# A change to a kernel

A Trainium2 kernel in Tile. Each change is traced through the code before it is run; then its result is given, and at the end why.

## The inputs

From the reference program:

~~~python
kernel_name = 'mk_gnn_resnorm_d4_gnn_r8_44db38'
~~~

The reference program's inputs, by name, type and shape:

~~~text
x: float32 [6250, 128]
src: int32 [100000]
dst: int32 [100000]
edge_attr_128: float32 [100000, 128]
edge_type_3: int32 [100000]
edge_weight: float32 [100000]
L0_gnn_u: float32 [64, 128]
L0_gnn_W0: float32 [128, 384]
L0_gnn_b0: float32 [128]
L0_gnn_W1: float32 [128, 128]
L0_gnn_b1: float32 [128]
L0_gnn_W2: float32 [128, 128]
L0_gnn_b2: float32 [128]
L0_gnn_g0: float32 [128]
L0_gnn_bt0: float32 [128]
L0_gnn_g1: float32 [128]
L0_gnn_bt1: float32 [128]
L0_gnn_g2: float32 [128]
L0_gnn_bt2: float32 [128]
L1_gnn_W: float32 [128, 128]
L1_gnn_b: float32 [128]
L2_gnn_Wmsg: float32 [3, 256, 128]
L2_gnn_bmsg: float32 [3, 128]
L2_gnn_Wupd: float32 [256, 128]
L2_gnn_bupd: float32 [128]
L2_gnn_gamma: float32 [128]
L2_gnn_beta: float32 [128]
L3_gnn_W: float32 [128, 128]
L3_gnn_b: float32 [128]
L3_gnn_gamma: float32 [128]
L3_gnn_beta: float32 [128]
~~~

## The kernel

This version passes the check below. Parts that the changes do not touch are left out, as marked.

~~~python
import math
from contextlib import ExitStack
import concourse.bass as bass
import concourse.tile as tile
from concourse import mybir
from concourse._compat import with_exitstack
from concourse.masks import make_identity
F32 = mybir.dt.float32
F16 = mybir.dt.float16
BF16 = mybir.dt.bfloat16
I32 = mybir.dt.int32
AF = mybir.ActivationFunctionType
OP = mybir.AluOpType
AX = mybir.AxisListType
N, E, D = 6250, 100000, 128
NW = 49
NP = NW * 128
NB = 13
CH = E // 128
ET = E - CH * 128
UN = 11
# ... lines 22 to 28 stand in the diff
X1, X2, X3 = 3840, 2304, 2816
TW = 640.0
# ... lines 31 to 36 stand in the diff
    q = min(max(q, 0.0), 1.0)
    return N * q * q + sg * 2.0 * N * q * math.sqrt(q * (1.0 - q) / E)
def window(c0, c1, sg=6.0, pad=3):
    lo = int(math.floor(quant(128.0 * c0 / E, -sg))) - pad
    hi = int(math.ceil(quant(128.0 * c1 / E, sg))) + pad + 1
    return max(lo, 0), min(hi, NP)
WIN = [window(c, c + 1) for c in range(NCH)]
WINB = [window(CB * b, CB * b + CB, 5.0) for b in range(NBD)]
def cols(x, k):
    return min(512, x - 512 * k)
def blocks(x):
    return (x + 511) // 512
def pairs(x, k):
    r = []
    for b in range(NBD):
        x0, x1 = max(WINB[b][0], 512 * k), min(WINB[b][1], 512 * k + 512, x)
        if x0 < x1:
            r.append((b, x0, x1))
    return r
# ... lines 56 to 62 stand in the diff
    return 128 * (r + 1) <= n - 4.5 * math.sqrt(n)
def ready_band(ratio, r):
    for b in range(NBD):
        if need(E / N * 128.0 * ratio * (b + 1) / NBD, r):
            return b
    return NBD - 1
LEVB = [ready_band(1.0, r) for r in range(NLEV)]
LEV48 = 15
LEVB48 = [ready_band(106.0 / 128.0, r) for r in range(LEV48)]
GROUPS = [([0], 0), ([1], 0), ([2, 3], 0), ([4, 5, 6], 0), (list(range(8)), 1), ([7, 8, 9, 10], 0),
          (list(range(11, NLEV)), 0), (list(range(8, LEV48)), 1)]
SPILL = (("six", 1, I32), ("yix", 1, I32), ("dh", 1, F16), ("dl", 1, F32), ("wt", 1, F32), ("sta", 5, F16))
class Gnn:
    def __init__(self, ctx, tc, a, out):
        self.ctx, self.tc, self.nc, self.a, self.out = ctx, tc, tc.nc, a, out
        self.const = ctx.enter_context(tc.tile_pool(name="const", bufs=1))
        self.dram = ctx.enter_context(tc.tile_pool(name="dram", bufs=1, space=bass.MemoryType.DRAM))
    def setup(self):
        nc, tc, a = self.nc, self.tc, self.a
        c = self.const
        self.ident = c.tile([128, 128], F32, name="ident")
        make_identity(nc, self.ident)
        self.ones = c.tile([1, 128], F32, name="ones")
        nc.vector.memset(self.ones, 1.0)
        ws = ExitStack()
        wt = ws.enter_context(tc.tile_pool(name="wtmp", bufs=1))
        def load(name, src, shape, pool=c):
            t = pool.tile(shape, F32, name=name)
            nc.scalar.dma_start(t, src)
            return t
        def col(name, src):
            return load(name, src.rearrange("(d o) -> d o", o=1), [128, 1])
        def row(name, src):
            return load(name, src.rearrange("(o d) -> o d", o=1), [1, 128])
        def brow(name, src):
            return load(name, bass.AP(tensor=src.tensor, offset=src.offset, ap=[[0, 128], [1, 128]]), [128, 128])
        w0 = load("w0", a["L0_gnn_W0"], [128, 384], wt)
        w1 = load("w1", a["L0_gnn_W1"], [128, 128], wt)
        w2 = load("w2", a["L0_gnn_W2"], [128, 128], wt)
# ... lines 102 to 116 left out
        with tc.tile_pool(name="wps", bufs=2, space=bass.MemoryType.PSUM) as ps:
# ... lines 118 to 123 left out
            self.w0a = tr("w0a", w0[:, 0:128])
            self.w0b = tr("w0b", w0[:, 128:256])
            w0c = tr("w0c", w0[:, 256:384], wt)
            self.w12 = [tr("w1t", w1), tr("w2t", w2)]
# ... lines 128 to 135 left out
            for t in range(3):
                for k, dst in ((0, self.m2[:, t, :]), (1, self.p2[:, 1 + t, :])):
# ... lines 138 to 140 left out
                    nc.scalar.copy(dst, p)
# ... lines 142 to 170 left out
    def transpose_block(self, ps, wk, b, bufs=2, x=None):
# ... lines 172 to 181 left out
    def bcast(self, p, col, b):
        for j in range(min(4, NW - 4 * b)):
            self.nc.tensor.transpose(p[:, 128 * j:128 * j + 128],
                                     col[:, 4 * b + j:4 * b + j + 1].to_broadcast([128, 128]), self.ident)
    def bn_fold(self, wk, h, g, bt):
# ... lines 187 to 192 left out
        sc = wk.tile([128, 2], F32, name="bnc")
        nc.vector.tensor_scalar(sc[:, 0:1], mv[:, 1:2], EPS, None, op0=OP.add)
        nc.scalar.activation(sc[:, 0:1], sc[:, 0:1], AF.Sqrt)
        nc.vector.reciprocal(sc[:, 0:1], sc[:, 0:1])
        nc.vector.tensor_mul(sc[:, 0:1], sc[:, 0:1], g)
        nc.vector.tensor_mul(sc[:, 1:2], mv[:, 0:1], sc[:, 0:1])
        nc.vector.tensor_sub(sc[:, 1:2], bt, sc[:, 1:2])
        return sc
    def ln(self, wk, dst, y, k):
# ... lines 202 to 212 left out
        for j in range(k):
            nc.vector.tensor_scalar(dst[:, j, :], y[:, j, :], mv[:, j, 0:1], r[:, j:j + 1], op0=OP.subtract, op1=OP.mult)
    def rows_ap(self, d, b, k):
        return d[512 * b:512 * b + 128 * k].rearrange("(j p) d -> p j d", p=128)
    def stats_block(self, wk, b):
# ... lines 218 to 223 left out
        nc.vector.tensor_mul(f4[:, :, 0:3], st[:, :, 1:4], st[:, :, 5:6].to_broadcast([128, k, 3]))
# ... lines 225 to 236 left out
    def node_l0(self, vt, done, h=None, xsrc=None):
        nc, tc = self.nc, self.tc
        with tc.tile_pool(name="n0p", bufs=2, space=bass.MemoryType.PSUM) as ps, tc.tile_pool(name="n0w", bufs=2) as wk, \
# ... lines 240 to 250 left out
            for l in range(2):
                sc = self.bn_fold(wk, h, self.l0g[l], self.l0t[l])
                ws = wk.tile([128, 128], F32, name="n0ws", bufs=1)
                nc.vector.tensor_scalar(ws, self.w12[l], sc[:, 0:1], None, op0=OP.mult)
                p = ps.tile([128, 512], F32, name="n0")
                nc.tensor.matmul(p[:, 0:1], self.w12[l], sc[:, 1:2], start=True, stop=True)
# ... lines 257 to 264 left out
            sc = self.bn_fold(wk, h, self.l0g[2], self.l0t[2])
            self.finish_bn(ps, wk, h, sc, done, xsrc)
    def finish_bn(self, ps, wk, h, sc, done, xsrc=None):
        nc = self.nc
        dg = wk.tile([128, 128], F32, name="fbd", bufs=1)
        nc.vector.tensor_scalar(dg, self.ident, sc[:, 0:1], None, op0=OP.mult)
        p = ps.tile([128, 512], F32, name="fbp")
        nc.tensor.transpose(p[0:1, 0:128], sc[:, 1:2], self.ident)
# ... lines 273 to 286 left out
    def node_l1(self, ps, wk, b, agg, sc):
# ... lines 288 to 293 left out
        for j in range(k):
            nc.scalar.activation(y[:, j, :], q[:, j, :], AF.Copy, scale=self.st[:, 4 * b + j, sc:sc + 1])
# ... lines 296 to 306 left out
    def node_l2(self, ps, wk, b, agg, sc):
# ... lines 308 to 313 left out
        for j in range(k):
            nc.scalar.activation(y[:, j, :], q[:, j, :], AF.Copy, scale=self.st[:, 4 * b + j, sc:sc + 1])
        with tc.issue_after(last.ins):
# ... lines 317 to 322 left out
            for j in range(k):
                s = slice(128 * j, 128 * j + 128)
                p = ps.tile([128, 4, 128], F32, name="n2a")
                nc.tensor.matmul(p, xt[:, s], self.p2, start=True, stop=False, skip_group_check=True)
                nc.tensor.matmul(p[:, 0, :], ft[:, s], self.b2, start=False, stop=True, skip_group_check=True)
# ... lines 328 to 332 left out
        gb = self.l2gam[:, None, :].to_broadcast([128, k, 128])
        bb = self.l2bet[:, None, :].to_broadcast([128, k, 128])
# ... lines 335 to 340 left out
    def store_x3(self, z, b, k, d):
        nc = self.nc
        for j in range(k):
            nc.scalar.activation(z[:, j, :], self.xn[:, 4 * b + j, :], AF.Copy, scale=self.st[:, 4 * b + j, 6:7])
# ... lines 345 to 357 left out
    def finish_l3(self, h):
        nc, tc = self.nc, self.tc
        with tc.tile_pool(name="f3p", bufs=2, space=bass.MemoryType.PSUM) as ps, tc.tile_pool(name="f3w", bufs=2) as wk:
            sc = self.bn_fold(wk, h, self.l3g, self.l3t)
            def done(ps, wk, b, k):
                if b < NB - 1:
                    nc.sync.dma_start(self.rows_ap(self.out, b, k), self.xn[:, 4 * b:4 * b + k, :])
                else:
                    nc.sync.dma_start(self.out[512 * b:N], self.xn[0:N - 512 * b, 4 * b, :])
            self.finish_bn(ps, wk, h, sc, done)
    def token(self, i):
        self.tok.append(i.ins)
    def pace(self, i):
        k = int(self.npace * PACE)
        self.npace += 1
        if k < len(self.tok):
            self.tc.add_manual_dep(i.ins, self.tok[k].name, NOSYNC, reason="pace")
    def check(self, wk, v, bound, op):
        nc = self.nc
        p, f = v.shape
        t = wk.tile([128, 128], F32, name="ck")
        if isinstance(bound, float):
            nc.vector.tensor_scalar(t[:p, :f], v, bound, None, op0=op)
        else:
            nc.vector.tensor_tensor(t[:p, :f], v, bound, op=op)
        nc.vector.tensor_reduce(self.bad[:p, self.nbad:self.nbad + 1], t[:p, :f], axis=AX.X, op=OP.max)
        self.nbad += 1
    def front(self, sc):
        nc, tc, a, c = self.nc, self.tc, self.a, self.fc
        ident = self.ident
        self.idh = sc.tile([128, 128], F16, name="idh")
        nc.vector.tensor_copy(self.idh, ident)
        pi = c.tile([128, 3], I32, name="pi")
        nc.gpsimd.iota(pi[:, 0:1], pattern=[[0, 1]], base=0, channel_multiplier=1)
        nc.vector.tensor_scalar(pi[:, 1:2], pi[:, 0:1], 4, None, op0=OP.arith_shift_right)
        nc.vector.tensor_scalar(pi[:, 2:3], pi[:, 0:1], 15, None, op0=OP.bitwise_and)
        pf = c.tile([128, 3], F32, name="pf")
# ... lines 395 to 403 stand in the diff
        nc.vector.tensor_copy(self.iop, self.io[:, :, None].to_broadcast([128, 648, 2]))
        self.iof = c.tile([128, 176], F32, name="iof")
        nc.vector.tensor_copy(self.iof, self.io[:, 0:176])
        self.U = sc.tile([128, 128], F16, name="U")
        nc.vector.tensor_scalar(self.U, self.io[:, 0:128], pf[:, 0:1], None, op0=OP.is_gt)
        self.sel = sc.tile([128, 67], F16, name="sel")
        nc.vector.memset(self.sel, 0.0)
        nc.vector.memset(self.sel[:, 33:34], 1.0)
        self.ones16 = c.tile([128, 1], F16, name="ones16")
        nc.vector.memset(self.ones16, 1.0)
        self.ones32 = c.tile([128, 1], F32, name="ones32")
        nc.vector.memset(self.ones32, 1.0)
        self.zero16 = c.tile([128, 512], F16, name="zero16")
        nc.vector.memset(self.zero16, 0.0)
        self.wsb = sc.tile([NW, 1], F32, name="wsb")
        nc.vector.tensor_scalar(self.wsb, pf[0:NW, 0:1], float(LROW), None, op0=OP.mult)
        self.lst = self.dram.tile([NW * LROW, 1], I32, name="lst")
        self.base = c.tile([NW, NBD + 1], F32, name="base")
        nc.vector.memset(self.base[:, 0:1], 0.0)
        self.cntb = c.tile([NW, NBD], F32, name="cntb")
        self.thr = c.tile([NW, NBD + 1], F32, name="thr")
        nc.scalar.dma_start(self.thr, a["const"][4 * NCH:4 * NCH + NW * (NBD + 1)].rearrange("(w b) -> w b", w=NW))
        self.ws = sc.tile([128, NCH], F16, name="ws")
        self.V = sc.tile([128, NCH // 2, 2, 2], F16, name="V")
        self.VD = sc.tile([128, B1 * CB // 2, 3, 2], F16, name="VD")
        self.spill = {n: self.dram.tile([128, NCH, k], dt, name="sp" + n) for n, k, dt in SPILL}
        k1i = sc.tile([128, 3, CB], I32, name="k1i")
        nc.gpsimd.iota(k1i, pattern=[[0, 3], [8, CB]], base=0, channel_multiplier=0)
# ... lines 432 to 441 stand in the diff
        r0 = 102 * g
        R = min(102, NCH - r0)
        t = wk.tile([128, 6, 128], I32, name="ld", bufs=1)
        f = wk.tile([128, 6, 128], F32, name="ldf", bufs=1)
        wf = wk.tile([128, 128], F32, name="ldw", bufs=1)
        win = wk.tile([128, 4, 102], F32, name="win", bufs=1)
        nc.sync.dma_start(win[:, :, 0:R], bass.AP(tensor=a["const"].tensor, offset=a["const"].offset + r0,
                                                  ap=[[0, 128], [NCH, 4], [1, R]]))
        full = R if g < 7 else R - 1
        if g == 7:
            nc.vector.memset(t[:R, 0:2, :], NW * 128)
            nc.vector.memset(t[:R, 2:3, :], 0)
            nc.vector.memset(wf[:R], 0.0)
        for dst, nm in ((t[:, 0, :], "src"), (t[:, 1, :], "dst"), (t[:, 2, :], "edge_type_3"), (wf, "edge_weight")):
            nc.sync.dma_start(dst[:full], a[nm][r0 * 128:(r0 + full) * 128].rearrange("(r p) -> r p", p=128))
            if g == 7:
                nc.sync.dma_start(dst[full:R, 0:ET], a[nm][(r0 + full) * 128:E].rearrange("(r p) -> r p", p=ET))
        nc.vector.tensor_scalar(t[:R, 3, :], t[:R, 0, :], 7, None, op0=OP.arith_shift_right)
        nc.vector.tensor_scalar(t[:R, 4, :], t[:R, 0, :], 127, None, op0=OP.bitwise_and)
        nc.vector.tensor_copy(f[:R, 0:5], t[:R, 0:5, :])
        nc.vector.tensor_scalar(f[:R, 0], f[:R, 0], float(NP - 1), None, op0=OP.min)
        nc.vector.scalar_tensor_tensor(f[:R, 5], f[:R, 2], float(NP), f[:R, 0], op0=OP.mult, op1=OP.add)
        pa = ps.tile([128, 512], F32, name="fr", bufs=1)
        pb = ps.tile([128, 512], F32, name="bk", bufs=1)
        def tr(p, q, src):
            o = p[:, 102 * q:102 * q + R]
            nc.tensor.transpose(o, src, ident[:R, :R])
            return o
        def pr(x):
            return x.rearrange("p (c i) -> p c i", i=2)
        sl = slice(r0, r0 + R)
        tw, tp, ts, ty6 = tr(pa, 0, f[:R, 3, :]), tr(pa, 1, f[:R, 4, :]), tr(pa, 2, f[:R, 0, :]), tr(pa, 3, f[:R, 5, :])
        pd, ty, pw = tr(pb, 0, f[:R, 1, :]), tr(pb, 1, f[:R, 2, :]), tr(pb, 2, wf[:R, :])
        Vv = self.V.rearrange("p c v i -> p v c i")[:, :, r0 // 2:(r0 + R) // 2, :]
# ... lines 476 to 488 left out
            self.check(wk, v, 0.0, OP.is_lt)
            self.check(wk, v, win[0:n, q, c0:c1], OP.is_ge)
        both(dl[:, 0:full], 1, 128, 0, full)
        nd = min(R, B1 * CB - r0)
        if nd > 0:
            both(db[:, :nd], 3, 128, 0, nd)
        if g == 7:
            both(dl[0:ET, full:R], 1, ET, full, R)
        for q in range(3):
            nc.vector.tensor_scalar(sta[:, 0:R, q], ty, float(q), None, op0=OP.is_equal)
        nc.scalar.copy(one["wt"][:, 0:R], pw)
        nc.scalar.activation(sta[:, 0:R, 3], pw, AF.Copy, scale=SWT)
        nc.vector.scalar_tensor_tensor(sta[:, 0:R, 4], pw, SWT, sta[:, 0:R, 3], op0=OP.mult, op1=OP.subtract)
        for n, k, dt in SPILL:
            nc.sync.dma_start(self.spill[n][:, sl, :], o[n][:, 0:R, :])
        if nd > 0:
            Dv = self.VD.rearrange("p c v i -> p v c i")[:, :, r0 // 2:(r0 + nd) // 2, :]
            nc.vector.tensor_scalar(db[:, :nd], db[:, :nd], 0.0, TW - 1.0, op0=OP.max, op1=OP.min)
            nc.vector.scalar_tensor_tensor(Dv[:, 0], pr(ty[:, :nd]), TW, pr(db[:, :nd]), op0=OP.mult, op1=OP.add)
            nc.vector.tensor_scalar(Dv[:, 0], Dv[:, 0], 1.0, None, op0=OP.add)
            nc.scalar.copy(Dv[:, 1], pr(sta[:, 0:nd, 3]))
            nc.scalar.copy(Dv[:, 2], pr(sta[:, 0:nd, 4]))
    def sort_to(self, n, w, ps):
        while self.nsort < n:
            while self.ngrp < min(8, (self.nsort + 3) // 3 + (0 if self.nsort < 2 else 1)):
                self.front_group(self.ngrp, w, ps)
                self.ngrp += 1
            nxt = self.sort_front(self.nsort, w, ps) if self.nsort < NBD else None
            if self.pend is not None:
                self.sort_back(*self.pend)
            self.pend = nxt
            self.nsort += 1
    def sort_front(self, b, w, ps):
        nc = self.nc
# ... lines 523 to 529 stand in the diff
            nc.tensor.matmul(T[0:CB, 0:NW], self.sel[:, 33 - cc:67 - cc], oh[:, cc // 2, :, cc % 2],
                             start=(cc == 0), stop=(cc == CB - 1))
        Ts = w.tile([CB, NW], F16, name="Ts")
        nc.scalar.copy(Ts, T[0:CB, 0:NW])
        cp = fr[:, 64:128]
        nc.tensor.matmul(cp[0:CB, 0:NW], self.U[0:CB, 0:CB], Ts, start=True, stop=True)
        Cs = w.tile([CB, NW], F16, name="Cs")
        nc.scalar.copy(Cs, cp[0:CB, 0:NW])
        cn = fr[:, 128:192]
        nc.tensor.matmul(cn[0:NW, 0:1], Ts, self.ones16[0:CB], start=True, stop=True)
        nc.vector.tensor_copy(self.cntb[:, b:b + 1], cn[0:NW, 0:1])
        nc.vector.tensor_add(self.base[:, b + 1:b + 2], self.base[:, b:b + 1], self.cntb[:, b:b + 1])
        ixf = w.tile([NW, 1], F32, name="ixf")
# ... lines 543 to 549 stand in the diff
            nc.tensor.matmul(S[:, 0:k], self.U, oh[:, 5 * q:5 * q + k], start=True, stop=False, skip_group_check=True)
            for j in range(2 * k):
                nc.tensor.matmul(S[:, j // 2, :, j % 2], self.idh[0:CB, 10 * q + j:10 * q + j + 1].to_broadcast([CB, 128]), Cs, start=False,
                                 stop=(j == 2 * k - 1), skip_group_check=True)
            self.token(nc.vector.tensor_mul(prod[:, 5 * q:5 * q + k], oh[:, 5 * q:5 * q + k], S[:, 0:k]))
        sp = fr[:, 192:256]
        for j in range(NW):
            nc.tensor.matmul(sp[:, 0:CB], self.idh, prod[:, :, j, :], start=(j == 0), stop=(j == NW - 1))
        sl = w.tile([128, CB // 2, 2], F16, name="sl")
        nc.scalar.copy(sl.rearrange("p a b -> p (a b)"), sp[:, 0:CB])
        return b, w, ps, oh, sl, ix
    def sort_back(self, b, w, ps, oh, sl, ix):
        nc = self.nc
        NV = 5 if b < B1 else 2
        ce = ps.tile([128, 512], F32, name="bk", bufs=1)
        for h0 in range(0, CB // 2, 6):
            h1 = min(CB // 2, h0 + 6)
            n = h1 - h0
            os = w.tile([128, 6, 128, 2], F16, name="os", bufs=2)
            self.token(nc.vector.tensor_tensor(os[:, 0:n], self.iop[:, None, 0:128, :].to_broadcast([128, n, 128, 2]),
                                               sl[:, h0:h1, None, :].to_broadcast([128, n, 128, 2]), op=OP.is_equal))
            pv = w.tile([128, 6, 5, NW, 2], F16, name="pv", bufs=2)
            for v in range(NV):
                src = self.V[:, :, v] if v < 2 else self.VD[:, :, v - 2]
                self.token(nc.vector.tensor_tensor(pv[:, 0:n, v], oh[:, h0:h1],
                                                   src[:, 17 * b + h0:17 * b + h1, None, :].to_broadcast([128, n, NW, 2]),
                                                   op=OP.mult))
            for cc in range(2 * h0, 2 * h1):
                nc.tensor.matmul(ce[:, 0:NV * NW], os[:, cc // 2 - h0, :, cc % 2], pv[:, cc // 2 - h0, 0:NV, :, cc % 2],
                                 start=(cc == 0), stop=(cc == CB - 1))
        cs = w.tile([128, NV, NW], F32, name="cs")
        nc.scalar.copy(cs.rearrange("p a b -> p (a b)"), ce[:, 0:NV * NW])
        if b < B1:
            cl = self.cell[:, b]
            i2 = w.tile([128, 2, NW], I32, name="i2")
# ... lines 585 to 601 left out
        self.token(nc.vector.tensor_add(L[:, 0], L[:, 0], L[:, 1]))
        lp = ce[:, 256:384]
        nc.tensor.transpose(lp[0:NW, 0:128], L[:, 0], self.ident)
        li = w.tile([NW, 128], I32, name="li")
        self.token(nc.vector.tensor_copy(li, lp[0:NW, 0:128]))
        nc.gpsimd.indirect_dma_start(out=self.lst, out_offset=bass.IndirectOffsetOnAxis(ap=ix[:, 0:1], axis=0),
                                     in_=li, in_offset=None)
    def load_level(self, r, w, ps, w48=None):
        nc = self.nc
        n = NW - 1 if w48 is None else w48
        li = w.tile([NW, 128], I32, name="lvi", bufs=3)
        if w48 is None:
            src = self.lst.rearrange("(w l) o -> w (l o)", l=LROW)[0:n, 128 * r:128 * r + 128]
        else:
            o = (NW - 1) * LROW + 128 * r
            src = self.lst[o:o + 128 * n].rearrange("(r l) o -> r (l o)", l=128)
# ... lines 618 to 622 left out
        Li = w.tile([128, 3, NW], I32, name="lvL")
# ... lines 624 to 627 left out
        nc.vector.tensor_scalar(f[:, 0:n], Li[:, 1, 0:n], 0.0, 1000.0, op0=OP.is_equal, op1=OP.mult)
# ... lines 629 to 632 left out
    def l0_group(self, first_group, rs, wss, w, ps):
        nc, a = self.nc, self.a
        for t0 in range(0, len(wss), 3):
# ... lines 636 to 638 left out
            for j in range(k):
                ws = wss[t0 + j]
                oh = {}
                for q in range(0, len(rs), 4):
                    n = len(rs[q:q + 4])
                    o = w.tile([128, 4, 128], F32, name="goh", bufs=2)
                    nc.vector.tensor_tensor(o[:, 0:n], self.iof[:, None, 0:128].to_broadcast([128, n, 128]),
                                            self.slv[:, ws, rs[q]:rs[q] + n, None].to_broadcast([128, n, 128]), op=OP.is_equal)
                    for i in range(n):
                        r = rs[q] + i
                        g = self.G[:, self.ng % NG]
# ... lines 650 to 652 left out
                        nc.tensor.matmul(acc[:, j, 0:129], o[:, i], g[:, 0:129], start=first, stop=(r == rs[-1]),
                                         skip_group_check=True)
# ... lines 655 to 660 left out
    def l0(self, h1, srt):
        nc, tc = self.nc, self.tc
        with tc.tile_pool(name="gat", bufs=2) as w, tc.tile_pool(name="srp", bufs=2, space=bass.MemoryType.PSUM) as ps:
# ... lines 664 to 667 left out
            for rs, last in GROUPS:
                nb = (LEVB48 if last else LEVB)[rs[-1]]
                self.sort_to(nb + 2, sw, ps)
# ... lines 671 to 675 left out
                self.sort_to(min(NBD + 1, nb + 2 + LEAD), sw, ps)
                self.l0_group(last not in seen, rs, [NW - 1] if last else list(range(NW - 1)), w, ps)
                seen.add(last)
                if self.nsort == NBD + 1 and srt is not None:
# ... lines 680 to 682 left out
                    self.hl1 = hp.tile([128, NW, 2, 128], F16, name="hl1")
                    for n, k, dt in SPILL:
                        t = hp.tile([128, NCH, k], dt, name="l" + n)
                        nc.sync.dma_start(t, self.spill[n])
                        setattr(self, n, t if k > 1 else t.rearrange("p c k -> p (c k)"))
                    self.z3 = self.hl1.rearrange("p a b c -> p (a b c)").bitcast(F32).rearrange("p (a c) -> p a c", c=128)
            self.check(w, self.cntb, 128.0, OP.is_gt)
            self.check(w, self.base[:, 1:NBD + 1], self.thr[:, 0:NBD], OP.is_lt)
            self.check(w, self.base[:, NBD:NBD + 1], self.thr[:, NBD:NBD + 1], OP.is_gt)
    def mlp(self):
        nc = self.nc
        rc = self.rc
        nc.vector.tensor_scalar(rc, self.S[:, :, 128], 1.0, None, op0=OP.max)
        nc.vector.reciprocal(rc, rc)
        def vt(ps, wk, b):
            k = min(4, NW - 4 * b)
            p = ps.tile([128, 512], F32, name="vtp", bufs=1)
            for j in range(k):
                v = wk.tile([128, 128], F32, name="ve", bufs=1)
                nc.vector.tensor_scalar(v, self.S[:, 4 * b + j, 0:128], rc[:, 4 * b + j:4 * b + j + 1], None, op0=OP.mult)
                nc.tensor.transpose(p[:, 128 * j:128 * j + 128], v, self.ident)
            t = wk.tile([128, 512], F32, name="vtt", bufs=1)
            nc.vector.tensor_copy(t[:, 0:128 * k], p[:, 0:128 * k])
            return t[:, 0:128 * k]
        def done(ps, wk, b, k):
            self.store_hl(self.hl1, self.t1d, b, k)
        self.node_l0(vt, done, h=self.flat, xsrc=self.x_block)
    def store_hl(self, hl, d, b, k):
        nc = self.nc
        x = self.xn[:, 4 * b:4 * b + k, :]
        t = hl[:, 4 * b:4 * b + k]
        nc.scalar.activation(t[:, :, 0, :], x, AF.Copy, scale=SX)
        nc.vector.scalar_tensor_tensor(t[:, :, 1, :], x, SX, t[:, :, 0, :], op0=OP.mult, op1=OP.subtract)
        if d is not None:
            nc.sync.dma_start(self.rows_ap(d, b, k), t.rearrange("p j h d -> p j (h d)"))
# ... lines 718 to 776 stand in the diff
        if nm == "e":
            return [self.celle[:, b]]
        return [self.cell[:, b, 2], self.cell[:, b, 3]]
    def head_stats(self, ps, wk):
        nc = self.nc
        self.hblk = [b for b in range(NB) if 512 * b + 512 <= X1]
        for b in self.hblk:
            sta = ps.tile([128, 512], F32, name="lsta", bufs=1)
            nc.tensor.matmul(sta, self.zero16[:, 0:128], self.zero16, start=True, stop=False, skip_group_check=True)
            cs = [c for c in range(NCH) if touch(c, b)]
            for i in range(0, len(cs), 2):
                self.stat_chunks(wk, sta, b, cs[i:i + 2])
            self.take_stats(ps, wk, b, sta)
    def hot2(self, wk, cs):
        nc = self.nc
        w = max(WIN[c][1] - WIN[c][0] for c in cs)
        o = wk.tile([128, 176, 2], F16, name="o2", bufs=4)
        n = len(cs)
        nc.vector.tensor_tensor(o[:, 0:w, 0:n], self.iop[:, 0:w, 0:n],
                                self.dh[:, None, cs[0]:cs[0] + n].to_broadcast([128, w, n]), op=OP.is_equal)
        return [o[:, :, i] for i in range(n)]
    def stat_chunks(self, wk, sta, b, cs, os=None):
        nc = self.nc
        for c, o in zip(cs, os or self.hot2(wk, cs)):
            lo, hi = WIN[c]
            x0, x1 = max(lo, 512 * b), min(hi, 512 * b + 512)
            if x0 < x1:
                nc.tensor.matmul(sta[0:5, x0 - 512 * b:x1 - 512 * b], self.sta[:, c, :], o[:, x0 - lo:x1 - lo],
                                 start=False, stop=False, skip_group_check=True)
    def layer(self, l):
        nc, tc = self.nc, self.tc
        ix = self.yix if l == 2 else self.six
        table = {1: self.t1d, 2: self.t2d, 3: self.t3d}[l]
        X = {1: X1, 2: X2, 3: X3}[l]
        c0 = min(c for c in range(NCH) if WIN[c][1] > X)
        kd = blocks(X)
        WG = 7
        with tc.tile_pool(name="lw", bufs=2) as wk, tc.tile_pool(name="lp", bufs=1, space=bass.MemoryType.PSUM) as ps:
# ... lines 815 to 818 left out
            else:
                zero = self.zero16
            tails = {b: [c for c in range(c0, NCH) if touch(c, b)] if 512 * b + 512 > X else [] for b in range(NB)}
            acc, sta, dfin = {}, {}, set()
            def bank(b):
                if b not in acc:
                    if tails[b]:
                        acc[b] = ps.tile([128, 512], F32, name="lacc", bufs=2)
                        nc.tensor.matmul(acc[b], zero[:, 0:128], zero, start=True, stop=False, skip_group_check=True)
# ... lines 828 to 830 left out
            def finish(b):
                k = min(4, NW - 4 * b)
                if l == 3:
                    for j in range(k):
                        nc.tensor.matmul(acc[b][:, 128 * j:128 * j + 128], self.z3[:, 4 * b + j, :], self.ident,
                                         start=False, stop=False, skip_group_check=True)
# ... lines 837 to 849 left out
            def dense(b):
                n = cols(X, b)
# ... lines 852 to 855 left out
                for w0 in range(0, NW, WG):
                    if l == 2:
                        t = wk.tile([128, WG, 512], F16, name="dat")
                        nc.sync.dma_start(t[:, :, 0:n], self.at[b][:, w0:w0 + WG, 0:n])
                        e = wk.tile([128, WG, 512], I32, name="dae")
                        nc.sync.dma_start(e[:, :, 0:n], self.ae[b][:, w0:w0 + WG, :])
                        eh = e.rearrange("p w n -> p (w n)").bitcast(F16).rearrange("p (w n h) -> p w n h", w=WG, h=2)
                    elif l == 1:
                        t = wk.tile([128, WG, 512], F16, name="dat", bufs=3)
                        nc.sync.dma_start(t[:, :, 0:n], self.at[b][:, w0:w0 + WG, :])
                    else:
                        t = wk.tile([128, WG, 512], F32, name="daw", bufs=3)
                        nc.sync.dma_start(t[:, :, 0:n], self.aw[b][:, w0:w0 + WG, :])
                    for j in range(WG):
                        ws = w0 + j
                        if l == 3:
                            nc.tensor.matmul(A[:, 0:n], self.z3[:, ws, :], t[:, j, 0:n],
                                             start=(ws == 0 and not tails[b]), stop=False, skip_group_check=True)
                        elif l == 1:
                            for p in range(2):
                                nc.tensor.matmul(A[:, 0:n], self.hl1[:, ws, p, :], t[:, j, 0:n],
                                                 start=(ws == 0 and p == 0 and not tails[b]), stop=False, skip_group_check=True)
# ... lines 878 to 884 left out
                if l == 2:
                    sv = []
                    for v in range(3):
                        sv.append(wk.tile([128, 512], F32, name="sv", bufs=3))
                        nc.scalar.activation(sv[v][:, 0:n], S[v][:, 0:n], AF.Copy, scale=SY / SX * (1.0 if v == 0 else 2.0 ** 24))
                    for v in range(3):
                        nc.tensor.matmul(bank(b)[:, 0:n], self.ms[:, v, :], sv[v][:, 0:n], start=(v == 0 and not tails[b]),
                                         stop=False, skip_group_check=True)
# ... lines 893 to 900 left out
            def stat_bank(b):
                if b not in sta:
                    sta[b] = ps.tile([128, 512], F32, name="lsta", bufs=2)
                    nc.tensor.matmul(sta[b], zero[:, 0:128], zero, start=True, stop=False, skip_group_check=True)
# ... lines 905 to 910 left out
            for i, c in enumerate(range(c0, NCH)):
                lo, hi = WIN[c]
                if l < 3:
                    g = wk.tile([128, 256], F16, name="tg", bufs=12)
# ... lines 915 to 923 left out
                else:
                    o = wk.tile([128, 256], F32, name="to3", bufs=4)
                    nc.vector.tensor_scalar(o[:, 0:hi - lo], self.iof[:, 0:hi - lo], self.dl[:, c:c + 1],
                                            self.wt[:, c:c + 1], op0=OP.is_equal, op1=OP.mult)
                    parts = [g]
                for b in range(max(lo, X // 512 * 512) // 512, (hi - 1) // 512 + 1):
                    x0, x1 = max(lo, 512 * b, X), min(hi, 512 * b + 512)
                    for part in parts:
                        if x0 < x1:
                            nc.tensor.matmul(bank(b)[:, x0 - 512 * b:x1 - 512 * b], part, o[:, x0 - lo:x1 - lo],
                                             start=False, stop=False, skip_group_check=True)
# ... lines 935 to 942 left out
            for _ in gen:
# ... lines 944 to 948 left out
    def take_stats(self, ps, wk, b, sta):
# ... lines 950 to 963 left out
        nc.vector.tensor_scalar(s[:, :, 4], s[:, :, 4], 1.0 / SWT, None, op0=OP.mult)
        self.stats_block(wk, b)
    def y_block(self, ps, wk, b):
# ... lines 967 to 969 left out
        for j in range(k):
# ... lines 971 to 973 left out
            t = wk.tile([128, 3, 2, 128], F16, name="yhl")
            nc.scalar.activation(t[:, :, 0, :], p, AF.Copy, scale=SY)
# ... lines 976 to 978 left out
    def fast(self):
        nc, tc, dr = self.nc, self.tc, self.dram
        self.t1d = dr.tile([NP, 256], F16, name="t1d")
        self.t2d = dr.tile([3 * NP, 256], F16, name="t2d")
        self.t3d = dr.tile([NP, 128], F32, name="t3d")
        self.at = [dr.tile([128, NW, cols(X1, k)], F16, name=f"at{k}") for k in range(blocks(X1))]
        self.ae = [dr.tile([128, NW, cols(X2, k)], I32, name=f"ae{k}") for k in range(blocks(X2))]
        self.aw = [dr.tile([128, NW, cols(X3, k)], F32, name=f"aw{k}") for k in range(blocks(X3))]
        with tc.tile_pool(name="fc", bufs=1) as self.fc:
# ... lines 988 to 997 left out
            self.front(srt.enter_context(tc.tile_pool(name="sc", bufs=1, side="right")))
            h1 = ExitStack()
            with tc.tile_pool(name="l0s", bufs=1) as sp, tc.tile_pool(name="bw", bufs=2) as self.bw, \
                    tc.tile_pool(name="bp", bufs=2, space=bass.MemoryType.PSUM) as self.bp:
                self.eix = sp.tile([128, NW, NLEV], I32, name="eix")
                self.cell = sp.tile([128, B1, 4, NW + 1], F16, name="cell")
# ... lines 1004 to 1006 left out
                self.G = sp.tile([128, NG, 132], F32, name="G")
# ... lines 1008 to 1010 left out
                self.l0(h1, srt)
# ... lines 1012 to 1016 left out
            with h1, tc.tile_pool(name="hp", bufs=1) as self.hp:
                self.hl2 = self.hp.tile([128, NW, 2, 128], F16, name="hl2")
# ... lines 1019 to 1028 left out
    def guard(self):
        nc, tc = self.nc, self.tc
        with tc.tile_pool(name="gdp", bufs=1, space=bass.MemoryType.PSUM) as ps, tc.tile_pool(name="gdw", bufs=1) as wk:
# ... lines 1032 to 1046 left out
            fi = wk.tile([1, 1], I32, name="gdi")
# ... lines 1048 to 1050 left out
    def gen_agg(self, dst, M, seg, lhs, nper=1):
        nc, tc = self.nc, self.tc
        HB = 7
        with tc.tile_pool(name="gc", bufs=1) as gc, tc.tile_pool(name="gk", bufs=2) as gk, \
# ... lines 1055 to 1058 left out
            for half in range(2):
                n0 = 512 * HB * half
                nb = min(HB, NB - HB * half)
                W = 512 * nb
                nc.gpsimd.iota(io, pattern=[[1, 512 * HB]], base=n0, channel_multiplier=0,
                               allow_small_or_imprecise_dtypes=True)
                acc = gp.tile([128, HB, 512], F32, name="gacc")
                for b in range(nb):
                    nc.tensor.matmul(acc[:, b, :], zero[:, 0:128], zero, start=True, stop=False, skip_group_check=True)
                def body(e0, rows, per):
                    sg = gk.tile([128, UN], I32, name="gsg")
# ... lines 1070 to 1072 left out
                    get = lhs(gk, e0, rows, per)
                    for u in range(per):
                        l = get(u)
                        oh = gk.tile([128, 512 * HB], F32, name="goh")
                        nc.vector.tensor_scalar(oh[:rows, :W], io[:rows, :W], sf[:rows, u:u + 1], None, op0=OP.is_equal)
                        for b in range(nb):
                            nc.tensor.matmul(acc[:M, b, :], l, oh[:rows, 512 * b:512 * b + 512],
                                             start=False, stop=False, skip_group_check=True)
# ... lines 1081 to 1083 left out
                for b in range(nb):
                    w = min(512, NP - n0 - 512 * b)
                    nc.scalar.copy(dst[:M, n0 + 512 * b:n0 + 512 * b + w], acc[:M, b, :w])
# ... lines 1087 to 1104 left out
    def lhs_stats(self):
        nc, a = self.nc, self.a
        def f(gk, e0, rows, per):
            ty = self.ld(gk, "gty", a["edge_type_3"], e0, rows, per, I32)
# ... lines 1109 to 1113 left out
            for k in range(3):
                nc.vector.tensor_scalar(t[:rows, :per, 1 + k], tf[:rows, :per], float(k), None, op0=OP.is_equal)
# ... lines 1116 to 1118 left out
    def lhs_gather(self, table, typed=False, weighted=False):
        nc, a = self.nc, self.a
        def f(gk, e0, rows, per):
            ix = self.ld(gk, "gix", a["src"], e0, rows, per, I32)
            if typed:
                ty = self.ld(gk, "gty", a["edge_type_3"], e0, rows, per, I32)
# ... lines 1125 to 1127 left out
                ix = gk.tile([128, UN], I32, name="gix2")
# ... lines 1129 to 1133 left out
            def get(u):
                nc.gpsimd.indirect_dma_start(out=t[:rows, u, :], out_offset=None, in_=table,
                                             in_offset=bass.IndirectOffsetOnAxis(ap=ix[:rows, u:u + 1], axis=0))
                if weighted:
                    nc.vector.tensor_scalar(t[:rows, u, :], t[:rows, u, :], w[:rows, u:u + 1], None, op0=OP.mult)
                return t[:rows, u, :]
            return get
        return f
    def general(self):
# ... lines 1143 to 1146 left out
        with tc.tile_pool(name="gagg", bufs=1) as ga:
            agg = ga.tile([128, NP], F32, name="agg")
            self.load_x(ga)
            self.gen_agg(agg, 5, a["dst"], self.lhs_stats())
# ... lines 1151 to 1170 left out
            self.gen_agg(agg, 128, a["dst"], self.lhs_gather(self.x1d))
# ... lines 1172 to 1183 left out
            self.gen_agg(agg, 128, a["dst"], self.lhs_gather(self.y2d, typed=True))
# ... lines 1185 to 1189 left out
            self.gen_agg(agg, 128, a["dst"], self.lhs_gather(self.x3d, weighted=True))
            with tc.tile_pool(name="gnh", bufs=1) as hp:
                h = hp.tile([128, NP], F32, name="h3")
                with tc.tile_pool(name="gnp", bufs=2, space=bass.MemoryType.PSUM) as ps, tc.tile_pool(name="gnw", bufs=2) as wk:
                    for b in range(NB):
# ... lines 1195 to 1197 left out
                        for j in range(k):
                            nc.scalar.activation(z[:, j, :], self.xn[:, 4 * b + j, :], AF.Copy,
                                                 scale=self.st[:, 4 * b + j, 6:7])
# ... lines 1201 to 1227 left out
_INS = ['x', 'src', 'dst', 'edge_attr_128', 'edge_type_3', 'edge_weight', 'L0_gnn_u', 'L0_gnn_W0', 'L0_gnn_b0',
# ... lines 1229 to 1231 left out
def kernel(**inputs):
# ... lines 1233 to 1242 left out
    for i, win in enumerate((WIN, [WINB[c // CB] for c in range(NCH)])):
# ... lines 1244 to 1259 left out
~~~

## The check

Each version is built for the chip and then run in the instruction-level simulator with its race detector on. The run must end, and the outputs must be finite and agree with the reference within bounds. A version can fail by a data race, a semaphore race, a deadlock, NaN or inf, wrong values, a read of memory that it has not written, or a refusal by the build. The simulator fills memory that was never written with NaN and refuses most reads of bytes that still belong to an earlier tile. Tile gives a tile its slot at its first write; tiles of one tag take their slots in the order in which the code first writes them, while other ready work may be reordered; a deadlock over slots is found when the kernel is built.

## Change 1, to the kernel above

~~~diff
--- before.py
+++ after.py
@@ -22,7 +22,7 @@
 EPS = 1e-5
 NBD, CB, NCH = 23, 34, 782
 LROW = 2304
-NG = 12
+NG = 10
 LEAD = 3
 NLEV = 17
 NST = 10
@@ -31,6 +31,8 @@
 SX = 1024.0
 SY = 256.0
 SWT = 4096.0
+KGROUPS = [[0], [1, 2], [3, 4], [5], [6], [7]]
+WB, NBH, NBE, NBW = 4, 8, 7, 14
 PACE = 2.0
 NOSYNC = mybir.DependencyInfo(mybir.DependencyClass.NoSync, mybir.DependencyReason.DATA)
 def quant(q, sg):
@@ -56,7 +58,13 @@
 def bands(x):
     return max(b for b in range(NBD) if WINB[b][0] < x) + 1
 B1, B2, B3 = bands(X1), bands(X2), bands(X3)
-RC = max(sum(x1 - x0 for _, x0, x1 in pairs(X1, k)) for k in range(blocks(X1)))
+def spans(ks):
+    span = {}
+    for k in ks:
+        for b, x0, x1 in pairs(X1, k):
+            span[b] = (min(x0, span.get(b, (x0, x1))[0]), x1)
+    return span
+RC = max(sum(x1 - x0 for x0, x1 in spans(ks).values()) for ks in KGROUPS)
 def touch(c, b):
     return WIN[c][0] < min(512 * b + 512, NP) and WIN[c][1] > 512 * b
 def need(n, r):
@@ -395,9 +403,6 @@
         nc.vector.tensor_copy(pf, pi)
         nc.vector.tensor_scalar(pf[:, 1:2], pf[:, 1:2], 1.0, None, op0=OP.add)
         nc.vector.tensor_scalar(pf[:, 2:3], pf[:, 2:3], 128.0, None, op0=OP.mult)
-        self.iwp = sc.tile([128, CB // 2, NW, 2], F16, name="iwp")
-        nc.gpsimd.iota(self.iwp, pattern=[[0, CB // 2], [1, NW], [0, 2]], base=0, channel_multiplier=0,
-                       allow_small_or_imprecise_dtypes=True)
         self.io = c.tile([128, 648], F16, name="io")
         nc.gpsimd.iota(self.io, pattern=[[1, 648]], base=0, channel_multiplier=0, allow_small_or_imprecise_dtypes=True)
         self.iop = c.tile([128, 648, 2], F16, name="iop")
@@ -432,10 +437,8 @@
         self.k1 = sc.tile([128, 3 * CB], F32, name="k1")
         nc.vector.tensor_scalar(self.k1, k1i.rearrange("p a b -> p (a b)"), pf[:, 1:2], None, op0=OP.add)
         self.pf = pf
-        lz = sc.tile([NW, LROW // 8], I32, name="lz")
-        nc.vector.memset(lz, 0)
-        nc.scalar.dma_start(self.lst.rearrange("(w k l) o -> w k (l o)", k=8, l=LROW // 8),
-                            lz[:, None, :].to_broadcast([NW, 8, LROW // 8]))
+        nc.scalar.dma_start(self.lst.rearrange("(w k l) o -> w k (l o)", k=LROW // 256, l=256),
+                            self.zero16[0:NW].bitcast(I32)[:, None, :].to_broadcast([NW, LROW // 256, 256]))
     def front_group(self, g, wk, ps):
         nc, a = self.nc, self.a
         ident, pf = self.ident, self.pf
@@ -523,7 +526,8 @@
         wsv = self.ws.rearrange("p (c i) -> p c i", i=2)
         C2 = slice(17 * b, 17 * b + 17)
         oh = w.tile([128, 17, NW, 2], F16, name="oh")
-        self.token(nc.vector.tensor_tensor(oh, wsv[:, C2, None, :].to_broadcast([128, 17, NW, 2]), self.iwp, op=OP.is_equal))
+        self.token(nc.vector.tensor_tensor(oh, wsv[:, C2, None, :].to_broadcast([128, 17, NW, 2]),
+                                           self.iop[:, None, 0:NW, :].to_broadcast([128, 17, NW, 2]), op=OP.is_equal))
         fr = ps.tile([128, 512], F32, name="fr", bufs=1)
         T = fr[:, 0:64]
         for cc in range(CB):
@@ -543,7 +547,7 @@
         nc.vector.scalar_tensor_tensor(ixf, self.base[:, b:b + 1], float(LROW - 128), self.wsb, op0=OP.min, op1=OP.add)
         ix = w.tile([NW, 1], I32, name="ix")
         nc.vector.tensor_copy(ix, ixf)
-        prod = w.tile([128, 17, NW, 2], F16, name="prod", bufs=2)
+        prod = w.tile([128, 17, NW, 2], F16, name="prod", bufs=1)
         for q in range(4):
             k = min(5, 17 - 5 * q)
             S = ps.tile([128, 5, NW, 2], F32, name="S")
@@ -718,59 +722,61 @@
     def build(self):
         nc, tc = self.nc, self.tc
         wk, ps = self.bw, self.bp
-        for k in range(blocks(X1)):
-            specs = [("t", X1, F16, self.at[k])]
-            if k < blocks(X2):
-                specs.append(("e", X2, I32, self.ae[k]))
-            if k < blocks(X3):
-                specs.append(("w", X3, F32, self.aw[k]))
-            for w0 in range(0, NW, 4):
-                wn = min(4, NW - w0)
+        H = WB // 2
+        for ks in KGROUPS:
+            specs = [("t", X1, F16, self.at), ("e", X2, I32, self.ae), ("w", X3, F32, self.aw)]
+            span = spans(ks)
+            for w0 in range(0, NW, WB):
+                wn = min(WB, NW - w0)
                 w2 = (wn + 1) // 2
-                par = pairs(X1, k)
                 def pv(x):
                     return x[:, w0:w0 + 2 * w2].rearrange("p (a i) -> p a i", i=2)
-                rhs, hot = {}, {}
-                off = 0
-                r = wk.tile([128, 2, RC, 2], F16, name="br", bufs=2)
-                for b, x0, x1 in par:
+                rhs, hot, lhs = {}, {}, {}
+                r, off = wk.tile([128, H, RC, 2], F16, name="br", bufs=2), 0
+                for b, (x0, x1) in span.items():
                     n, l0 = x1 - x0, WINB[b][0]
-                    rhs[b] = r[:, 0:w2, off:off + n, :]
+                    rhs[b] = r[:, 0:w2, off:off + n]
                     off += n
                     self.pace(nc.vector.tensor_tensor(
                         rhs[b], self.iop[:, None, x0 - l0 + 1:x1 - l0 + 1, :].to_broadcast([128, w2, n, 2]),
                         pv(self.cell[:, b, 1])[:, :, None, :].to_broadcast([128, w2, n, 2]), op=OP.is_equal))
-                    hot[b] = wk.tile([128, 2, 128, 2], F16, name="bh", bufs=9)
+                    hot[b] = wk.tile([128, H, 128, 2], F16, name="bh", bufs=NBH)
                     self.pace(nc.vector.tensor_tensor(
                         hot[b][:, 0:w2], self.iop[:, None, 0:128, :].to_broadcast([128, w2, 128, 2]),
                         pv(self.cell[:, b, 0])[:, :, None, :].to_broadcast([128, w2, 128, 2]), op=OP.is_equal))
                 for nm, nb, dt, dst in specs:
-                    nco = cols(nb, k)
-                    bs = pairs(nb, k)
-                    todo = []
-                    for b, x0, x1 in bs:
+                    for b in span:
+                        if not any(b == q for k in ks if k < blocks(nb) for q, _, _ in pairs(nb, k)):
+                            continue
+                        lhs[nm, b] = []
                         for m in self.masks(nm, b):
                             l = hot[b]
                             if m is not None:
-                                l = wk.tile([128, 2, 128, 2], BF16 if nm == "e" else F16, name="bl" + nm,
-                                            bufs=8 if nm == "e" else 14)
+                                l = wk.tile([128, H, 128, 2], BF16 if nm == "e" else F16, name="bl" + nm,
+                                            bufs=NBE if nm == "e" else NBW)
                                 self.pace(nc.vector.tensor_tensor(l[:, 0:w2], hot[b][:, 0:w2],
                                                                   pv(m)[:, :, None, :].to_broadcast([128, w2, 128, 2]),
                                                                   op=OP.mult))
-                            todo.append((b, x0, x1, l))
-                    for j in range(wn):
-                        if j % 2 == 0:
-                            stage = wk.tile([128, 2, 512], dt, name="bs" + nm, bufs=2)
-                        p = ps.tile([128, 512], F32, name="bA", bufs=2)
-                        for i, (b, x0, x1, l) in enumerate(todo):
-                            nc.tensor.matmul(p[:, x0 - 512 * k:x1 - 512 * k], l[:, j // 2, :, j % 2],
-                                             rhs[b][:, j // 2, 0:x1 - x0, j % 2], start=(i == 0),
-                                             stop=(i == len(todo) - 1), skip_group_check=True)
-                        nc.scalar.activation(stage[:, j % 2, 0:nco], p[:, 0:nco], AF.Copy,
-                                             scale=1.0 / SWT if nm == "w" else 1.0)
-                        if j % 2 == 1 or j == wn - 1:
-                            j0 = j - j % 2
-                            nc.sync.dma_start(dst[:, w0 + j0:w0 + j + 1, :], stage[:, 0:j + 1 - j0, 0:nco])
+                            lhs[nm, b].append(l)
+                    for k in ks:
+                        if k >= blocks(nb):
+                            continue
+                        nco = cols(nb, k)
+                        todo = [(b, x0, x1, l) for b, x0, x1 in pairs(nb, k) for l in lhs[nm, b]]
+                        for j in range(wn):
+                            if j % 2 == 0:
+                                stage = wk.tile([128, 2, 512], dt, name="bs" + nm, bufs=2)
+                            p = ps.tile([128, 512], F32, name="bA", bufs=2)
+                            for i, (b, x0, x1, l) in enumerate(todo):
+                                o = x0 - span[b][0]
+                                nc.tensor.matmul(p[:, x0 - 512 * k:x1 - 512 * k], l[:, j // 2, :, j % 2],
+                                                 rhs[b][:, j // 2, o:o + x1 - x0, j % 2], start=(i == 0),
+                                                 stop=(i == len(todo) - 1), skip_group_check=True)
+                            nc.scalar.activation(stage[:, j % 2, 0:nco], p[:, 0:nco], AF.Copy,
+                                                 scale=1.0 / SWT if nm == "w" else 1.0)
+                            if j % 2 == 1 or j == wn - 1:
+                                j0 = j - j % 2
+                                nc.sync.dma_start(dst[k][:, w0 + j0:w0 + j + 1, :], stage[:, 0:j + 1 - j0, 0:nco])
     def masks(self, nm, b):
         if nm == "t":
             return [None]
~~~

### Trace

1. The hunks in order.
- `NG` 12→10: ring `G`.
- `KGROUPS`, `WB, NBH, NBE, NBW = 4, 8, 7, 14`: buffer counts of tags `bh`, `ble`, `blw` (were 9, 8, 14).
- `spans` and `RC`: width of tag `br`.
- `iwp` removed; `sort_front` reads `self.iop[:, None, 0:NW, :]`.
- `lz` removed; `lst` is zeroed from `zero16`.
- `prod` bufs 2→1.
- `build`: several column blocks share one `br` and `bh` set; order becomes group, window block, kind, `k`; the destination becomes `dst[k]`.

2. `G`. The ring is indexed `self.ng % NG`, and the matmul that reads `g[:, 0:129]` follows inside the same `i` iteration. Gather 10 reuses slot 0 after the matmul of gather 0, an earlier instruction in the code. A shorter ring costs overlap only. The gather itself (650–652) is left out; the printed index follows `NG`, and no constant 12 appears.

3. `iop` instead of `iwp`. The old tile held 0..48 by window, repeated over 17 and doubled over the last axis. `iop` is `[128, 648, 2]` F16, copied from `io`, an iota 0..647, so `iop[:, w, i] = w`. The slice broadcast to `[128, 17, 49, 2]` gives the same values. `io` and `iop` are written in `front`, before any sort. The access pattern has three free dims, 17 at step 0, then 49, then 2, both inputs in SBUF from partition 0, so it is legal on VectorE. The values agree.

4. Zeroing `lst`. `zero16` is `[128, 512]` F16; `[0:NW].bitcast(I32)` is `[49, 256]`. `LROW // 256 = 9` and 9·256 = 2304, so source `[49, 9, 256]` meets destination `[49, 9, 256]`, covering every row. The memset `nc.vector.memset(self.zero16, 0.0)` stands earlier in `front`, and F16 zero pairs are int32 zero. Is a repeating source allowed? The Trainium skill's DMA page says a source may repeat; only a destination must name each element once. The dtype is int32 on both sides, so HWDGE does no cast. It closes.

5. `prod` with one slot. Band b writes it in four `tensor_mul` pieces, and the 49 matmuls `sp` read it in the same `sort_front`. `sort_back` does not take `prod`. Band b+1's first write waits for those matmuls, which need nothing of band b+1. No cycle.

6. The live tiles in `build` need window numbers. `quant` is N·q² plus sg·2N·q·sqrt(q(1−q)/E), with q = 0.04352·b. Centre 11.837·b²; deviation at 5: 197.64·q^1.5·sqrt(1−q). Approximate WINB: b0 [0,18], b1 [7,57], b2 [39,120], b3 [94,207], b4 [173,318], b5 [275,453], b6 [400,612], b7 [549,795], b8 [721,1001], b9 [918,1231], b10 [1138,1484], b11 [1382,1761], b12 [1650,2060], b13 [1942,2383], b14 [2258,2729], b15 [2599,3098], b16 [2964,3490], b17 [3353,3904], b18 [3768,4340]. B1=19; blocks are 8, 5 and 6 for X1, X2, X3.

7. Can a tag be over-subscribed and deadlock? Bands per group:
- [0]: b0..b6, 7.
- [1,2]: b6..b11, 6.
- [3,4]: b11..b14, 4.
- [5]: b14..b16, 3; [6]: b15..b17, 3; [7]: b17, b18, 2.

`bh` holds at most 7 of 8. `ble` has one mask per band (`[self.celle[:, b]]`), 7 of 7. `blw` has two, 14 of 14. All of an iteration's tiles therefore have a slot before their readers, and the next iteration waits only for earlier instructions. The fit is exact for group [0], and b7 starts at 549, well past 512. No deadlock.

8. Names and keys. For group [5], kind `e`: `blocks(X2)=5`, so `any(...)` is false, `lhs` is not filled, and `if k >= blocks(nb): continue` skips the reader. For kind `w` at k=5, `pairs(2816, 5)` gives b14, b15; b16 is skipped in both places. For [3,4] with X2, k=4 gives b12, b13 and b14 up to 2304. Every `lhs[nm, b]` read was set.

9. Offsets. For b9 in [1,2], the span is (918, 1231). At k=1, x0=918, o=0, length 106; at k=2, x0=1024, o=106, length 207; 313 in all. The groups hold neighbouring blocks, so each union is contiguous. For b12 in [3,4], o=398 at k=4, length 12. For X2 at b14, x1=2304 truncates and o=0. The `iop` slice runs to x1−l0+1, at most about 550, inside 648. PSUM columns `x0 - 512*k` are those of the former code, and `start=(i == 0)` still opens one group per `p` tile, with the bands covering every column read.

10. Loop ends. w0=48: wn=1, w2=1, `pv` reads windows 48:50 of `NW + 1`=50, as the cell tile allows. `stage` opens at even j; the store at j=0 writes `stage[:, 0:1]`. `dst[k]` exists: lists of 8, 5 and 6 tiles. The stores remain on sync and are tracked through the DRAM tiles.

11. `RC`. [1,2] sums to 100+246+280+313+346+154 = 1439; [3,4] to about 1378; k0 to 697. The former maximum was about 750, at k5. `br` is RC·8 bytes: 11512 against 6008, twice, so +11008. Released: `bh` 1024, `ble` 1024, `G` 1056, `iwp` 3332, `lz` 1152, `prod` 3332, together 10920. With 32-byte padding, growth is 11008 and release 10976: +32 bytes net while sorting. After `srt` closes, `iwp`, `lz` and the sort tiles no longer count, so the `hl1`/spill phase sees +11008−2048−1056 = +7904. Does that phase fit? The `hl1`/spill tiles replace the sort buffers; the tiles in the left-out lines forbid a total. The question stays open as a risk, not a finding.

12. `pace`. Fewer `br`/`bh` writes change `npace`, but `if k < len(self.tok)` guards the index, and each edge points to a sort instruction. Sort instructions use no slot of the `bw` or `bp` pools in the printed lines, so no return edge exists.

13. Weighing. No ordering, index or value fault was found. The riskiest new access is the shared `br` read at `o = x0 - span[b][0]`, closed by the contiguous spans of step 9. The tightest count, 7 of 7 and 14 of 14, closes by step 7. The remaining doubt is SBUF space, which cannot be summed. The forecast is a pass, with a build refusal over space as the main alternative.

Verdict before the run: it passes the check (chance of passing: 80 in 100).

### Result

The version passed the check.

## Why change 1 passed

A near version deadlocked:

~~~text
DeadlockException: Deadlock detected!
Tile bA_13187 (needed by I-13188, InstMatmult from kernel.py::766) is waiting for a slot of tag 'bA' (without tag= or offset=, a tile's tag is its name) of pool 'bp' (bufs=2); all of that tag's slots are held by bA_13167, bA_13176.
Tile br_13158 (needed by I-13159, InstTensorTensor from kernel.py::734) is waiting for a slot of tag 'br' (without tag= or offset=, a tile's tag is its name) of pool 'bw' (bufs=5); all of that tag's slots are held by br_13138, br_13142, br_13146, br_13150, br_13154.
[cut]
~~~

From that version to this one (the hunks that bear on the fault; one other is left out):

~~~diff
--- before.py
+++ after.py
@@ -33,5 +33,5 @@
 SWT = 4096.0
 KGROUPS = [[0], [1, 2], [3, 4], [5], [6], [7]]
-WB, NBR, NBH, NBE, NBW, RB = 4, 5, 8, 7, 14, 480
+WB, NBH, NBE, NBW = 4, 8, 7, 14
 PACE = 2.0
 NOSYNC = mybir.DependencyInfo(mybir.DependencyClass.NoSync, mybir.DependencyReason.DATA)
@@ -59,4 +59,11 @@
     return max(b for b in range(NBD) if WINB[b][0] < x) + 1
 B1, B2, B3 = bands(X1), bands(X2), bands(X3)
+def spans(ks):
+    span = {}
+    for k in ks:
+        for b, x0, x1 in pairs(X1, k):
+            span[b] = (min(x0, span.get(b, (x0, x1))[0]), x1)
+    return span
+RC = max(sum(x1 - x0 for x0, x1 in spans(ks).values()) for ks in KGROUPS)
 def touch(c, b):
     return WIN[c][0] < min(512 * b + 512, NP) and WIN[c][1] > 512 * b
@@ -719,8 +726,5 @@
         for ks in KGROUPS:
             specs = [("t", X1, F16, self.at), ("e", X2, I32, self.ae), ("w", X3, F32, self.aw)]
-            span = {}
-            for k in ks:
-                for b, x0, x1 in pairs(X1, k):
-                    span[b] = (min(x0, span.get(b, (x0, x1))[0]), x1)
+            span = spans(ks)
             for w0 in range(0, NW, WB):
                 wn = min(WB, NW - w0)
@@ -729,9 +733,11 @@
                     return x[:, w0:w0 + 2 * w2].rearrange("p (a i) -> p a i", i=2)
                 rhs, hot, lhs = {}, {}, {}
+                r, off = wk.tile([128, H, RC, 2], F16, name="br", bufs=2), 0
                 for b, (x0, x1) in span.items():
                     n, l0 = x1 - x0, WINB[b][0]
-                    rhs[b] = wk.tile([128, H, RB, 2], F16, name="br", bufs=NBR)
+                    rhs[b] = r[:, 0:w2, off:off + n]
+                    off += n
                     self.pace(nc.vector.tensor_tensor(
-                        rhs[b][:, 0:w2, 0:n], self.iop[:, None, x0 - l0 + 1:x1 - l0 + 1, :].to_broadcast([128, w2, n, 2]),
+                        rhs[b], self.iop[:, None, x0 - l0 + 1:x1 - l0 + 1, :].to_broadcast([128, w2, n, 2]),
                         pv(self.cell[:, b, 1])[:, :, None, :].to_broadcast([128, w2, n, 2]), op=OP.is_equal))
                     hot[b] = wk.tile([128, H, 128, 2], F16, name="bh", bufs=NBH)
~~~

The place most likely to break was slot demand in `build`, where one set of tiles now serves several column blocks. In group `[0]` each `p` tile's matmuls read the `br` and the `bh`, `ble` or `blw` tiles of all its bands, and later matmuls read them again, so each of these tags must hold the whole group.

The passing version writes one `br` tile per window block, `r, off = wk.tile([128, H, RC, 2], F16, name="br", bufs=2), 0`, and gives each band a stretch of it: `rhs[b] = r[:, 0:w2, off:off + n]`, then `off += n`. `RC` is the largest group sum of spans, so every stretch fits. The demand on `br` is one slot of two, whatever the number of bands.

The near version wrote one `br` tile per band with `NBR` = 5. By the estimates, `[0]` has seven bands (b0 to b6) and `[1, 2]` has six (b6 to b11). The sixth band's write then needs a slot held by five tiles whose matmuls come later in code. The message shows this: a `br` tile waits while five are held. The `bA` tile waits too; likely its holders' matmuls need the missing `br`, though the message is cut there. The rule, from the message and code: tiles live together under one tag may not exceed its `bufs`.

`bh` needs 7 of 8, `ble` 7 of 7, `blw` 14 of 14.

On a chip. No chip run of this version is shown, and a pass in the simulator leaves that open.

The trace in hindsight. The forecast was right. Step 7 decided it, with step 11's `br` count: seven bands in `[0]` fit `bh`, `ble` and `blw`, and one `br` tile per window block replaces a slot per band.

Step 6's "Centre 11.837·b²" holds: with q = 0.04352·b, 6250·q² gives 0.04352² · 6250 = 11.837 times b²; the band limits remain estimates.

The result settles step 11's open doubt: SBUF space suffices. Step 2 rested partly on left-out gather lines. Step 12's claim of no return edge held in the run.

To carry over. When a loop is regrouped so that more tiles of one tag are live before their readers, count the tiles per tag for the largest group against `bufs`; carving all of them from one tile sized to the largest group's sum removes that count.
